# A change to a kernel

A Trainium2 kernel in raw Bass. Each change is traced through the code before it is run; then its result is given, and at the end why.

## The inputs

From the reference program:

~~~python
kernel_name = 'mk_gnn_preln_d2_gnn_r64_a2e471'
~~~

The reference program's inputs, by name, type and shape:

~~~text
x: float32 [100000, 128]
src: int32 [50000]
dst: int32 [50000]
edge_attr_20: float32 [50000, 20]
edge_weight: float32 [50000]
L0_gnn_W_l: float32 [128, 128]
L0_gnn_b_l: float32 [128]
L0_gnn_W_r: float32 [128, 128]
L0_gnn_b_r: float32 [128]
L0_gnn_att: float32 [4, 32]
L0_gnn_bias: float32 [128]
L1_gnn_W_in2f: float32 [128, 128]
L1_gnn_Wf1: float32 [20, 128]
L1_gnn_bf1: float32 [128]
L1_gnn_Wf2: float32 [128, 128]
L1_gnn_bf2: float32 [128]
L1_gnn_Wo1: float32 [128, 128]
L1_gnn_bo1: float32 [128]
L1_gnn_Wo2: float32 [128, 128]
L1_gnn_bo2: float32 [128]
~~~

## The kernel

This version passes the check below. Parts that the changes do not touch are left out, as marked.

~~~python
from contextlib import ExitStack
import concourse.bass as bass
from concourse import mybir
P = 128
F = 128
HEADS = 4
HC = F // HEADS
TILES = 4
C = TILES * P
J = 16
GROUP = J * P
QUADS = J // 4
J_ACT = J - 2
RX = 4
# ... lines 15 to 18 left out
PRE = 8
EARLY = (1, 1)
DEPTH = 24
GSEM = 4
PACK = 7
PR = 32
LAG = 12
LEAD = 4
# ... lines 27 to 33 stand in the diff
ACT = mybir.ActivationFunctionType
F32 = mybir.dt.float32
BF16 = mybir.dt.bfloat16
I32 = mybir.dt.int32
def turn(k, u):
    return k + u // 2 + 1
def gnn(nc, x, src, dst, edge_attr, edge_weight, W_l, b_l, W_r, b_r, att, bias,
        W_in, Wf1, bf1, Wf2, bf2, Wo1, bo1, Wo2, bo2, out):
    N = x.shape[0]
    E = src.shape[0]
    RBF = edge_attr.shape[1]
    NC = -(-E // C)
    NC += NC % 2
    NG = -(-N // GROUP)
    FULL = E // C
    REST = E - FULL * C
    assert NG == NC // 2 and NC % PACK == 0
    assert REST and NC == FULL + 1 and NC < P and NC >= 6 and NG >= 4
# ... lines 52 to 63 left out
    stage_dram = nc.dram_tensor("stage_dram", (STAGED, 2, P, TILES * F), F32).ap()
    with ExitStack() as ctx:
# ... lines 66 to 73 left out
        bank = [ctx.enter_context(nc.psum_tensor(f"bank{i}", [P, 512], F32)) for i in range(8)]
# ... lines 75 to 95 left out
        clear_rows = N + C - (NG - 1) * GROUP
        staged = [DEPTH + (2 * i + 1) * (NC - DEPTH) // (2 * STAGED) for i in range(STAGED)]
# ... lines 98 to 101 left out
        def landed(t):
            return 128 * sum(u not in staged for u in range(t % GSEM, t + 1, GSEM))
        zero = sb("zero", [P, clear_rows])
        ones = sb("ones", [P, 1], BF16)
        def stat(name, n, rings):
            return [{"six": sb(f"{name}_six{i}", [P, n, 6]),
                     "sum": sb(f"{name}_sum{i}", [P, n]),
# ... lines 109 to 129 left out
        a_hd = [sb(f"a_hd{i}", [P, C]) for i in range(LAG + 1)]
# ... lines 131 to 134 left out
        a_gate = sb("a_gate", [P, C])
        a_pv = sb("a_pv", [P, C])
        a_o = two("a_o", [P, C])
        a_xo = [sb(f"a_xo{i}", [P, TILES * F]) for i in range(4)]
# ... lines 139 to 212 left out
        a_xs = [sb(f"a_xs{i}", [P, TILES * F]) for i in range(DEPTH)]
        a_xd = [sb(f"a_xd{i}", [P, TILES * F]) for i in range(9)]
        with ExitStack() as place:
            f_pre = [place.enter_context(nc.sbuf_tensor(f"f_pre{i}", [P, J * F], F32)) for i in range(PRE - RX)] + d_x
        a_xd += [sb(f"a_xd{i}", [P, TILES * F]) for i in range(len(a_xd), DEPTH)]
        load_first = sem("load_first"); load_const = sem("load_const"); pool_setup = sem("pool_setup")
        load_raw = sem("load_raw"); load_weight = sem("load_weight")
        pool_step = sem("pool_step"); sync_step = sem("sync_step")
# ... lines 221 to 231 left out
        cleared = sem("cleared"); early_scattered = sems("early_scattered"); end_stored = sems("end_stored")
# ... lines 233 to 243 left out
        weighted = sem("weighted"); sum_scan = sem("sum_scan"); out_turned = sem("out_turned")
        x1_ready = sem("x1_ready")
        b_x_ld = sems("b_x_ld"); b_fa_ld = sems("b_fa_ld"); b_goes_ld = sems("b_goes_ld"); b_w_ld = sems("b_w_ld")
        b_src_ld = sems("b_src_ld"); sidx_ld = sems("sidx_ld"); b_col_ld = sems("b_col_ld")
        x1_scattered = sems("x1_scattered"); added = sems("added")
# ... lines 249 to 259 left out
        f_x1_ld = sems("f_x1_ld", RX); f_sum_ld = sems("f_sum_ld", RX); out_stored = sems("out_stored", RN)
        f_turned = sem("f_turned"); f_abs = sem("f_abs")
        f_exp = sem("f_exp"); f_ln = sem("f_ln"); f_s = sem("f_s"); f_y = sem("f_y"); f_out = sem("f_out")
        N_FIRST = 7
        N_CONST = 8
        N_RAW = 9
        in_slot = [len(range(i, NG, RN)) for i in range(RN)]
        HALF = NC // 2
# ... lines 268 to 276 stand in the diff
            start = g * GROUP if not isinstance(g, int) or g < NG - 1 else N - GROUP
            return a[bass.ds(start, GROUP), :].rearrange("(p j) f -> p (j f)", p=P)
        block = ctx.enter_context(nc.Block())
        @block.sync
        def _(sp):
            def const(tile, a, loaded=load_const):
                sp.dma_start(tile, a).then_inc(loaded, 16)
            def load(g, slot):
# ... lines 285 to 306 left out
            with sp.Fori(0, ROUNDS) as m:
# ... lines 308 to 310 left out
            for g in range(ROUNDS * RX, NG):
                if g == NG - 1:
                    sp.wait_ge(x1_stored[(g - 1) % RN], 16 * QUADS * in_slot[(g - 1) % RN])
                store(g, g % RX)
                if g + RX < NG:
# ... lines 316 to 319 left out
            def clear(k):
                if isinstance(k, int) and k == NG - 1:
# ... lines 322 to 325 left out
            def pack_rows(b):
                s = b % 2
                if b >= 2:
                    sp.wait_ge(rows_dve, by_dve(b - 2, "dec"))
                    sp.sem_inc(sync_step, 1)
# ... lines 331 to 334 left out
            def step_a(t):
                if t % PACK == 2 and t < NC:
                    pack_rows(t // PACK)
                c = t - LAG + 1
                if 0 <= c < NC:
                    if c >= 2:
                        sp.wait_ge(weighted, c - 1)
                        sp.sem_inc(sync_step, 1)
                    if c % PACK == 0:
                        sp.wait_ge(rows_dve, by_dve(c // PACK, "beta"))
                        sp.sem_inc(sync_step, 1)
                        sp.dma_start(beta_dram[c // PACK, :, :], p_beta[:, :]).then_inc(beta_stored, 16)
                        sp.wait_ge(beta_stored, 16 * (c // PACK + 1))
                        sp.sem_inc(sync_step, 1)
# ... lines 349 to 352 left out
                c = t - LAG - 1
                if 0 <= c < NC:
                    sp.wait_ge(x1_ready, c + 1)
                    if c >= 2:
                        sp.wait_ge(end_stored[c % 2], 16 * (c // 2))
                    sp.sem_inc(sync_step, 1)
                    sp.dma_start(x1_end_dram[c:c + 1, :, :].rearrange("o p f -> (o p) f"),
                                 a_xo[c % 4][:, :]).then_inc(end_stored[c % 2], 16)
                if t % 2 and t < NC:
                    clear(t // 2)
                if t + DEPTH - LAG - 2 in staged:
                    g = t + DEPTH - LAG - 2
                    i = staged.index(g)
                    if i:
                        sp.wait_ge(stage_loaded, 32 * i)
                        sp.sem_inc(sync_step, 1)
                    for sent in (weighted, x1_ready):
                        sp.wait_ge(sent, g - DEPTH + 1)
                        sp.sem_inc(sync_step, 1)
                    sp.dma_start(a_xs[g % DEPTH][:, :], stage_dram[i, 0, :, :]).then_inc(stage_loaded, 16)
                    sp.dma_start(a_xd[g % DEPTH][:, :], stage_dram[i, 1, :, :]).then_inc(stage_loaded, 16)
            for i in range(RN):
                sp.wait_ge(x1_stored[i], 16 * QUADS * in_slot[i])
                sp.sem_inc(sync_step, 1)
            sp.wait_ge(stage_stored, 32 * STAGED)
            sp.sem_inc(sync_step, 1)
            sp.dma_start(whole[:, :], whole_dram.rearrange("n o -> o n").broadcast_to([PR, NC])).then_inc(whole_loaded, 16)
            for t in range(NC + LAG + 2):
# ... lines 381 to 389 stand in the diff
                    sp.wait_ge(b_y_ready, t - 1)
                    sp.sem_inc(sync_step, 1)
                    sp.wait_ge(b_masked, t - 1)
                    sp.sem_inc(sync_step, 1)
                    sp.wait_ge(b_xo_ready, t - 1)
# ... lines 395 to 402 stand in the diff
                    sp.wait_ge(b_fa_turned, t - 1)
# ... lines 404 to 414 stand in the diff
                sp.dma_start(b_goes[s][:, :], goes_dram[bass.ds(NC - 1 - t, 1), :].broadcast_to([P, C])).then_inc(b_goes_ld[s], 16)
                sp.dma_start(b_w[s][:, :], weight_dram[bass.ds(NC - 1 - t, 1), :].broadcast_to([P, C])).then_inc(b_w_ld[s], 16)
                if t0 >= 2:
                    sp.wait_ge(b_at_ready, t - 1)
                    sp.sem_inc(sync_step, 1)
                sp.dma_start(b_src[s][:, :], src_dram[bass.ds(NC - 1 - t, 1), :].broadcast_to([P, C])).then_inc(b_src_ld[s], 16)
                sp.dma_start(b_col[s][:, :], columns[:, bass.ds(8 * (NC - 1 - t), 8)]).then_inc(b_col_ld[s], 16)
# ... lines 422 to 434 stand in the diff
                sp.dma_start(d_x[slot][:, :], node_rows(x1_dram, g)).then_inc(f_x1_ld[slot], 16)
            def step_f(g, slot, more=True):
                if more or g + RX < NG:
                    sp.wait_ge(f_turned, QUADS * g + QUADS)
                    load_sums(g + RX, slot)
                if not isinstance(g, int) or PRE <= g + RX - 1 < NG:
                    load_x1(g + RX - 1, (slot - 1) % RX)
# ... lines 442 to 446 left out
            for s in range(2):
                sp.wait_ge(added[s], 64 * HALF)
# ... lines 449 to 452 left out
            with sp.Fori(PRE // RX, ROUNDS) as m:
                for i in range(RX):
                    step_f(m * RX + i, i)
            for g in range(ROUNDS * RX, NG):
                if g == NG - 1:
# ... lines 458 to 462 left out
        def _(pool):
# ... lines 464 to 508 left out
            pool.sem_inc(pool_step, 1)
            pool.dma_start(weight_dram, weight_f[0:NC, :]).then_inc(store_setup, 16)
            pool.wait_ge(keep_ready, 5)
            pool.sem_inc(pool_step, 1)
# ... lines 513 to 522 left out
            def gather_src(t, h):
                if h == 0:
                    if t >= GSEM:
                        pool.wait_ge(gathered[t % GSEM], landed(t - GSEM))
                        pool.sem_inc(pool_step, 1)
                    if t >= DEPTH:
                        pool.wait_ge(weighted, t - DEPTH + 1)
                        pool.sem_inc(pool_step, 1)
                for j in (2 * h, 2 * h + 1):
                    pool.indirect_dma_start(a_xs[t % DEPTH][:, j * F:(j + 1) * F], None, x, column(t, j)).then_inc(gathered[t % GSEM], 16)
            def gather_dst(t, h):
                if h == 0 and t >= DEPTH:
                    pool.wait_ge(x1_ready, t - DEPTH + 1)
                    pool.sem_inc(pool_step, 1)
                for j in (2 * h, 2 * h + 1):
                    pool.indirect_dma_start(a_xd[t % DEPTH][:, j * F:(j + 1) * F], None, x, column(t, TILES + j)).then_inc(gathered[t % GSEM], 16)
            def early_scatters(t):
# ... lines 540 to 548 stand in the diff
                slot = DEPTH - 1 - i % SPARE
                if j == 0 and i >= SPARE:
                    pool.wait_ge(stage_stored, 32 * (i - SPARE + 1))
                    pool.sem_inc(pool_step, 1)
                for rows, n in ((a_xs, 0), (a_xd, TILES)):
                    pool.indirect_dma_start(rows[slot][:, j * F:(j + 1) * F], None, x, column(staged[i], n + j)).then_inc(stage_gathered[i % 2], 16)
                if j == TILES - 1 and i >= 1:
                    store_stage(i - 1)
            def store_stage(i):
                pool.wait_ge(stage_gathered[i % 2], 128 * (i // 2 + 1))
                if i >= 1:
                    pool.wait_ge(stage_stored, 32 * i)
                pool.sem_inc(pool_step, 1)
                for n, rows in enumerate((a_xs, a_xd)):
                    pool.dma_start(stage_dram[i, n, :, :], rows[DEPTH - 1 - i % SPARE][:, :]).then_inc(stage_stored, 16)
# ... lines 564 to 570 stand in the diff
                    store_stage(STAGED - 1)
                gather(t, h)
            for i in range(RN):
                pool.wait_ge(x1_stored[i], 16 * QUADS * in_slot[i])
                pool.sem_inc(pool_step, 1)
            pool.wait_ge(stage_stored, 32 * STAGED)
            pool.sem_inc(pool_step, 1)
            for t in range(FIRST, DEPTH):
# ... lines 579 to 581 left out
            rest = [(gather, t, h) for t in range(DEPTH, NC) if t not in staged for gather in (gather_src, gather_dst) for h in range(2)]
            done = 0
            for t in range(NC):
                early_scatters(t)
                until = min(len(rest), -(-len(rest) * (t + 1) // (NC - LAG - 6)))
                for gather, g, h in rest[done:until]:
                    gather(g, h)
                done = max(done, until)
            pool.wait_ge(cleared, 16 * NG)
            def scatters(k, u):
                s = u % 2
                pool.wait_ge(sidx_ld[s], 16 * turn(k, u))
                pool.wait_ge(b_xo_ready, 2 * k + u + 1)
                pool.sem_inc(pool_step, 1)
                for j in range(EARLY[1 - s], TILES):
                    pool.indirect_dma_start(x1_dram, bass.IndirectOffsetOnAxis(ap=sidx[s][:, j:j + 1], axis=0),
                                            b_xo[s][:, j * F:(j + 1) * F], None,
                                            bounds_check=bound, oob_is_err=False).then_inc(x1_scattered[s], 16)
            def adds(k, u, first=False):
                s = u % 2
                pool.wait_ge(b_at_ready, 2 * k + u + 1)
                pool.wait_ge(b_sum_ready, 2 * k + u + 1)
                if not first:
                    pool.wait_ge(added[1 - s], 64 * turn(k, u - 1))
                pool.sem_inc(pool_step, 1)
# ... lines 607 to 617 stand in the diff
            for u in range(2):
                adds(HALF, u - 2)
        def statistics(dve, st, n, six_done, sumdif_done, sq_done, var_done, at, count):
            dve.wait_ge(six_done, count)
            dve.tensor_tensor(st["sum"][:, 0:n], st["six"][:, 0:n, 1], st["six"][:, 0:n, 4], ALU.add)
            dve.tensor_tensor(st["sq"][:, 0:n], st["six"][:, 0:n, 2], st["six"][:, 0:n, 5], ALU.add)
            dve.tensor_tensor(st["dif"][:, 0:n], st["six"][:, 0:n, 1], st["six"][:, 0:n, 4], ALU.subtract).then_inc(sumdif_done, 1)
            dve.wait_ge(sumdif_done, count)
# ... lines 626 to 628 left out
            dve.tensor_tensor(st["var"][:, 0:n], st["sq"][:, 0:n], st["sq2"][:, 0:n], ALU.add).then_inc(var_done, 1)
# ... lines 630 to 634 left out
        def shifts(dve, st, n, rstd_done, shift_done, count):
            dve.wait_ge(rstd_done, count)
            dve.scalar_tensor_tensor(out=st["shift"][:, 0:n], in0=st["sum"][:, 0:n], scalar=-0.5, in1=st["rstd"][:, 0:n],
# ... lines 638 to 640 left out
        def _(dve):
# ... lines 642 to 646 left out
            def output_bias():
                dve.wait_ge(load_first, 16 * N_FIRST)
                dve.wait_ge(pool_setup, 2)
                dve.tensor_scalar(bo1_all[:, :], ident[:, :], 0.0, cols[:, 5:6], ALU.mult, ALU.add)
                dve.tensor_scalar(cols[:, 6:7], cols[:, 5:6], -1.0, None, ALU.mult).then_inc(weights_ready, 1)
                dve.wait_ge(index_turned, 1)
                for j in range(TILES):
                    dve.tensor_tensor(bo_row[:, j * F:(j + 1) * F], bo2_all[:, :], bank[7][:, 0:F], ALU.add)
                link(dve.tensor_tensor(part3[:, 0, 0:F], rows3[:, 0:F], rows3[:, F:2 * F], ALU.add))
                link(dve.tensor_tensor(part3[:, 0, F:2 * F], bo_row[0:3, 0:F], part3[:, 0, 0:F], ALU.add))
# ... lines 657 to 661 left out
                link(dve.scalar_tensor_tensor(out=sel3[:, 1, :], in0=part3b[:, 1, :], scalar=ident[0:3, 1:2], in1=sel3[:, 0, :],
                                              op0=ALU.mult, op1=ALU.add))
                link(dve.scalar_tensor_tensor(out=sel3[:, 0, :], in0=part3[:, 2, :], scalar=ident[0:3, 2:3], in1=sel3[:, 1, :],
                                              op0=ALU.mult, op1=ALU.add))
# ... lines 666 to 668 left out
            def edge_lists():
# ... lines 670 to 675 left out
                dve.scalar_tensor_tensor(out=scatter_f[:, :], in0=goes_f[:, :], scalar=float(SKIP), in1=rawf[:, 1, :],
                                         op0=ALU.mult, op1=ALU.add).then_inc(keep_ready, 1)
# ... lines 678 to 683 left out
                dve.tensor_scalar(last_b[:, 0:C], last_f[:, :], -1.0, FAR, ALU.add, ALU.mult)
                dve.tensor_scalar(last_b[:, C:C + 1], whole_f[:, :], -FAR, None, ALU.mult).then_inc(keep_ready, 1)
            def edge_weights():
# ... lines 687 to 691 left out
                dve.tensor_tensor(wlr[:, :], wl[:, :], wr[:, :], ALU.add)
# ... lines 693 to 702 left out
                dve.tensor_reduce(p_own0[:, 0:HEADS], parts_of.rearrange("p c h -> p h c"), mybir.AxisListType.X, ALU.add)
                link(dve.tensor_reduce(p_own0[:, 8:8 + PACK], parts_of, mybir.AxisListType.X, ALU.add))
# ... lines 705 to 707 left out
                dve.tensor_tensor(cols[:, 3:4], cols[:, 1:2], cols[:, 2:3], ALU.add).then_inc(weights_ready, 1)
            def index_columns():
# ... lines 710 to 721 left out
                for j in range(TILES):
                    last = dve.tensor_scalar(columns[:, :].rearrange("p (c i) -> p i c", i=8)[:, 4 + j, :],
                                             columns[:, :].rearrange("p (c i) -> p i c", i=8)[:, j, :],
                                             -1.0, dump[:, j:j + 1], ALU.mult, ALU.add)
# ... lines 726 to 733 left out
            def x1_d(g, slot, m, q):
                dve.wait_ge(d_mm, QUADS * g + q + 1)
                if q == 0 and not (isinstance(g, int) and g < RN):
                    dve.wait_ge(x1_stored[slot % RN], 16 * QUADS * (RX // RN * m + slot // RN))
                dve.tensor_tensor(d_x1[slot % RN][:, q * 512:(q + 1) * 512], bank[6 + q % 2][:, :],
                                  d_x[slot][:, q * 512:(q + 1) * 512], ALU.add).then_inc(d_x1_ready, 1)
            def statistics_d(g, slot):
                if not (isinstance(g, int) and g < 2):
# ... lines 742 to 744 left out
            def step_d(g, slot, m, front=True, back=True, back2=True, ahead=True):
# ... lines 746 to 748 left out
                if front:
# ... lines 750 to 753 left out
                if front:
                    dve.wait_ge(d_shift, g + 1)
                    if not (isinstance(g, int) and g < RN):
                        dve.wait_ge(d_turned, QUADS * (g - 1))
                    for j in range(J_ACT, J):
                        last = dve.tensor_scalar(d_n[slot % RN][:, j * F:(j + 1) * F], d_x[slot][:, j * F:(j + 1) * F],
                                                 st["rstd"][:, j:j + 1], st["shift"][:, j:j + 1], ALU.mult, ALU.add)
                    last.then_inc(d_norm_dve, 1)
                if ahead:
                    sums_d(g + 1, *after, 0)
                if back:
                    x1_d(g - 1, *before, 0)
                if ahead:
                    sums_d(g + 1, *after, 1)
                if back:
                    x1_d(g - 1, *before, 1)
                if ahead:
                    statistics_d(g + 1, after[0])
                if back:
                    x1_d(g - 1, *before, 2)
# ... lines 774 to 780 stand in the diff
            with dve.Fori(1, 1 + ROUNDS) as m:
                for i in range(RX):
                    step_d(m * RX + i, i, m)
            for g in range((1 + ROUNDS) * RX, NG + 1):
                step_d(g, g % RX, g // RX, front=g < NG, ahead=g < NG - 1)
            x1_d(NG - 1, (NG - 1) % RX, (NG - 1) // RX, 3)
            def row(ins, b, n):
                ins.then_inc(rows_dve, 1)
                dve.wait_ge(rows_dve, 20 * b + n)
            def sums_a(t):
# ... lines 791 to 796 left out
                for j in range(TILES):
                    dve.bn_stats(st["six"][:, n + j, :], a_xs[t % DEPTH][:, j * F:(j + 1) * F])
                for j in range(TILES):
                    last = dve.bn_stats(st["six"][:, n + TILES + j, :], a_xd[t % DEPTH][:, j * F:(j + 1) * F])
                if t % 2:
                    last.then_inc(six, 1)
            def tails(b):
# ... lines 804 to 806 left out
                row(dve.tensor_tensor(p_tail[:, 0:C], p_score[:, :], p_last[b % 2][:, 0:C], ALU.add), b, 1)
                row(dve.tensor_reduce(p_col[:, 0:1], p_tail[:, :], mybir.AxisListType.X, ALU.max), b, 2)
                dve.tensor_scalar(p_col[:, 1:2], p_col[:, 0:1], -1.0, None, ALU.mult).then_inc(rows_dve, 1)
            def tail_sums(b):
                dve.wait_ge(rows_act, by_act(b, "tail"))
                dve.tensor_reduce(p_col[:, 2:3], p_tail[:, :], mybir.AxisListType.X, ALU.add).then_inc(rows_dve, 1)
            def tail_logs(b):
                dve.wait_ge(rows_act, by_act(b, "log"))
                row(dve.tensor_tensor(p_col[:, 4:5], p_col[:, 3:4], p_col[:, 0:1], ALU.add), b, 5)
# ... lines 816 to 831 left out
            def carry_den(b):
                dve.wait_ge(rows_act, by_act(b, "ratio"))
                row(dve.tensor_tensor(p_own[:, 0:PACK], p_exp[:, 0:PACK], whole[:, PACK * b:PACK * b + PACK], ALU.mult), b, 10)
                dve.tensor_tensor_scan(p_den[:, 0:PACK], p_own[:, 0:PACK], p_exp[:, 8:8 + PACK], 1.0, ALU.mult, ALU.add).then_inc(rows_dve, 1)
            def carry_in(b):
                dve.wait_ge(rows_act, by_act(b, "lse"))
                row(dve.tensor_tensor(p_lse[b % 2][:, 1:PACK + 1], p_den[:, 0:PACK], p_max[:, 1:PACK + 1], ALU.add), b, 12)
                row(dve.tensor_tensor(p_own[:, 0:PACK], p_lse[b % 2][:, 0:PACK], own_col[:, 0:PACK], ALU.mult), b, 13)
                row(dve.tensor_reduce(p_col[:, 5:6], p_own[:, 0:PACK], mybir.AxisListType.X, ALU.add), b, 14)
# ... lines 841 to 844 left out
            def run_den(b):
# ... lines 846 to 850 left out
                dve.tensor_tensor_scan(p_run[:, 0:C], p_dec[:, :], p_tail[:, 0:C], 0.0, ALU.mult, ALU.add).then_inc(rows_dve, 1)
# ... lines 852 to 857 left out
            def step_a(t):
                c = t - LAG
                back = 0 <= c < NC
                front = t < NC
# ... lines 862 to 864 left out
                if front:
# ... lines 866 to 869 left out
                    dve.tensor_tensor(a_dif[:, :], a_hd[t % (LAG + 1)][:, :], bank[0][:, :], ALU.subtract).then_inc(differed, 1)
# ... lines 871 to 878 left out
                if front:
                    dve.wait_ge(v_copied, t + 1)
                    if t >= 1:
                        dve.wait_ge(score_mm, t)
                    dve.scalar_tensor_tensor(out=a_u[:, :], in0=bank[2][:, :], scalar=cols[:, 3:4], in1=a_xs[t % DEPTH][:, :],
                                             op0=ALU.add, op1=ALU.max).then_inc(edge_max, 1)
                if back:
# ... lines 886 to 901 stand in the diff
                    carry_max(b)
                if packed and phase == 2:
                    carry_in(b)
                    run_max(b)
                if packed and phase == 3:
                    run_den(b)
                if t + LEAD < NC:
                    sums_a(t + LEAD)
# ... lines 910 to 921 stand in the diff
            for t in range(LEAD):
                sums_a(t)
                if t % 2:
                    statistics(dve, stat_e[t // 2], 4 * TILES, six, sumdif, sq, var, t // 2, t // 2 + 1)
# ... lines 926 to 936 stand in the diff
                last = dve.memset(padded[:, :, RBF:RBF + 1], 1.0)
            last.then_inc(ones_set, 1)
            def sums_b(k, u, t0):
                s = u % 2
                dve.wait_ge(b_x_ld[s], 32 * turn(k, u))
                if t0 >= 2:
                    dve.wait_ge(b_norm, 2 * k + u - 1)
# ... lines 944 to 949 left out
            def mask_b(k, u):
# ... lines 951 to 956 left out
                dve.scalar_tensor_tensor(out=st["shift"][:, 0:TILES], in0=st["sum"][:, 0:TILES], scalar=-0.5, in1=st["sq"][:, 0:TILES],
                                         op0=ALU.mult, op1=ALU.mult).then_inc(b_shift, 1)
            def step_b(k, u, t0, ahead=True, front=True, mid=True, back=True):
# ... lines 960 to 962 left out
                if mid:
                    dve.wait_ge(b_hf, t)
                    dve.wait_ge(b_goes_ld[o], 16 * turn(k, u - 1))
                    dve.tensor_tensor_scan(b_fill[o][:, ::-1], b_goes[o][:, ::-1], bank[3][:, ::-1],
                                           0.0 if t0 == 1 else b_fill[s][:, 0:1], ALU.mult, ALU.add).then_inc(b_fill_ready, 1)
                    dve.wait_ge(b_filter, t)
                    dve.wait_ge(b_w_ld[o], 16 * turn(k, u - 1))
                    dve.scalar_tensor_tensor(out=b_t[:, :], in0=bank[4][:, :], scalar=cols[:, 4:5], in1=b_w[o][:, :],
                                             op0=ALU.add, op1=ALU.mult).then_inc(b_t_ready, 1)
                    dve.wait_ge(b_fill_ready, t)
                    dve.wait_ge(b_t_ready, t)
                    if t0 >= 2:
                        dve.wait_ge(b_msg_turned, t - 1)
                    dve.tensor_tensor(b_msg[:, :], b_fill[o][:, :], b_t[:, :], ALU.mult).then_inc(b_msg_ready, 1)
                if ahead:
                    sums_b(k, u + 1, t0 + 1)
                if front:
                    dve.wait_ge(b_ln_done, t + 1)
                    dve.scalar_tensor_tensor(out=b_s1[:, :], in0=bank[1][:, :], scalar=0.0, in1=b_ln[:, :],
                                             op0=ALU.max, op1=ALU.add).then_inc(b_s1_ready, 1)
                if mid:
                    dve.wait_ge(b_part1, t)
                    dve.tensor_tensor(b_rest[:, :], bank[5][:, :], b_rows[o][:, 0, :], ALU.subtract).then_inc(b_rest1, 1)
                if ahead:
                    mask_b(k, u + 1)
                if back:
# ... lines 989 to 992 left out
                    if t0 >= 4:
                        dve.wait_ge(added[s], 64 * turn(k, u - 4))
                    dve.tensor_tensor(b_at[s][:, :], b_dup[:, :], b_col[s][:, 0:TILES], ALU.add).then_inc(b_at_ready, 1)
                if mid:
                    dve.wait_ge(b_src_ld[o], 16 * turn(k, u - 1))
                    dve.wait_ge(b_col_ld[o], 16 * turn(k, u - 1))
                    if t0 >= 3:
# ... lines 1000 to 1006 left out
                    if t0 >= 2:
# ... lines 1008 to 1014 left out
            for u in range(4):
                step_b(0, u, u, mid=u >= 1, back=u >= 2)
            with dve.Fori(2, HALF - 1) as k:
                for u in range(2):
                    step_b(k, u, 4 + u)
            step_b(HALF - 1, 0, 4)
            step_b(HALF - 1, 1, 5, ahead=False)
            step_b(HALF, 0, 4, ahead=False, front=False)
            step_b(HALF, 1, 5, ahead=False, front=False, mid=False)
            def f_ssp(c, q, c0):
# ... lines 1025 to 1027 left out
                dve.scalar_tensor_tensor(out=f_ssp_out[q][:, :], in0=bank[q][:, :], scalar=cols[:, 6:7],
                                         in1=f_ln_out[q % 2][:, :], op0=ALU.max, op1=ALU.add).then_inc(f_s, 1)
            def f_rows(c, q, slot, m, c0):
                rows = d_x[slot]
                dve.wait_ge(f_y, c + 1)
                if isinstance(c, int) and c < QUADS * PRE:
# ... lines 1034 to 1036 left out
                elif q == 0:
# ... lines 1038 to 1040 left out
                dve.tensor_tensor(d_x1[slot % RN][:, q * 512:(q + 1) * 512], bank[4 + q][:, :],
                                  rows[:, q * 512:(q + 1) * 512], ALU.add).then_inc(f_out, 1)
            def f_group(g, slot, m, g0):
                for q in range(QUADS):
# ... lines 1045 to 1047 left out
                    elif g0:
# ... lines 1049 to 1051 left out
            with dve.Fori(1 + PRE // RX, 1 + ROUNDS) as m:
                for i in range(RX):
                    f_group(m * RX + i, i, m, RX)
            for g in range((1 + ROUNDS) * RX, NG):
                f_group(g, g % RX, g // RX, g)
            for n in (3, 2, 1):
                f_rows(QUADS * NG - n, QUADS - n, (NG - 1) % RX, (NG - 1) // RX, QUADS * NG - n)
        @block.scalar
        def _(act):
            act.preload_act_table_set("natural_log_exp_and_others")
            def step_d(g, slot, front=True, back=True, ahead=True):
                if front:
                    act.wait_ge(d_shift, g + 1)
                    if not (isinstance(g, int) and g < RN):
                        act.wait_ge(d_turned, QUADS * (g - 1))
                for q in range(QUADS):
                    if back:
                        c = QUADS * (g - 1) + q
                        act.wait_ge(d_turned, c + 1)
                        if not (isinstance(c, int) and c < 2):
                            act.wait_ge(d_mm, c - 1)
                        act.activation(turned[q % 2][:, :], bank[q][:, :], ACT.Relu).then_inc(d_relu, 1)
                    if front:
# ... lines 1075 to 1078 left out
                if ahead:
                    if not (isinstance(g, int) and g < 1):
# ... lines 1081 to 1083 left out
            for g in range(RX):
                step_d(g, g, back=g > 0)
            with act.Fori(1, 1 + ROUNDS) as m:
                for i in range(RX):
                    step_d(m * RX + i, i)
            for g in range((1 + ROUNDS) * RX, NG + 1):
                step_d(g, g % RX, front=g < NG, ahead=g < NG - 1)
# ... lines 1091 to 1093 left out
            def norms_dst(t):
                if t >= 1:
                    act.wait_ge(turned_dst, t)
                for j in range(TILES):
                    last = norm_tile(a_nd, a_xd[t % DEPTH], stat_e[t // 2 % 2], t % 2 * 2 * TILES + TILES + j, j)
                last.then_inc(norm_dst, 1)
            def norms_src(t):
# ... lines 1101 to 1103 left out
                for j in range(TILES):
                    last = norm_tile(a_ns, a_xs[t % DEPTH], stat_e[t // 2 % 2], t % 2 * 2 * TILES + j, j)
                last.then_inc(norm_src, 1)
            def step_a(t):
                front = t < NC
                ahead = t + 1 < NC
# ... lines 1110 to 1112 left out
                if front:
                    act.wait_ge(turned_dst, t + 1)
                    if t >= LAG + 1:
                        act.wait_ge(based, t - LAG)
                    act.activation(a_hd[t % (LAG + 1)][:, :], bank[1][:, :], ACT.Relu).then_inc(h_dst, 1)
# ... lines 1118 to 1120 left out
                if packed and phase == 1:
                    act.wait_ge(rows_dve, by_dve(b, "sum"))
# ... lines 1123 to 1135 left out
                if ahead:
                    norms_src(t + 1)
                if front:
# ... lines 1139 to 1143 left out
                    act.activation(a_xs[t % DEPTH][:, :], bank[3][:, :], ACT.Copy).then_inc(v_copied, 1)
# ... lines 1145 to 1158 left out
                if ahead:
# ... lines 1160 to 1166 left out
            norms_dst(0)
            for t in range(NC + PACK):
                step_a(t)
            def softplus(z, ab, ex, ln, z_done, abs_done, exp_done, ln_done, count, bias=0.0, between=lambda: None):
                act.wait_ge(z_done, count)
                act.activation(ab[:, :], z[:, :], ACT.Abs, bias=bias).then_inc(abs_done, 1)
                between()
                act.wait_ge(abs_done, count)
# ... lines 1175 to 1187 stand in the diff
                    act.wait_ge(b_turned, t)
                for j in range(TILES):
# ... lines 1190 to 1196 stand in the diff
                if front:
                    act.wait_ge(b_fa_turned, t + 1)
                    if t0 >= 1:
                        act.wait_ge(b_z1, t)
                    act.activation(b_f[:, :], bank[0][:, 0:P], ACT.Copy).then_inc(b_f_ready, 1)
                    act.wait_ge(b_turned, t + 1)
                    if t0 >= 1:
                        act.wait_ge(b_hf, t)
                    act.activation(b_h[:, :], bank[2][:, :], ACT.Copy).then_inc(b_h_ready, 1)
                    if t0 >= 1:
                        act.wait_ge(b_s1_ready, t)
                    softplus(bank[1], b_abs, b_exp, b_ln, b_z1, b_abs_done, b_exp_done, b_ln_done, t + 1)
                if mid:
                    act.wait_ge(b_msg_turned, t)
                    if t0 >= 3:
                        act.wait_ge(b_summed, t - 2)
                    act.activation(b_rows[o][:, 0, :], bank[5][:, :], ACT.Copy).then_inc(b_part1, 1)
                if ahead:
                    inverse_deviation(act, stat_e[o], TILES, b_var, b_logv, b_rstd, t + 2)
                if mid:
                    act.wait_ge(b_rest1, t)
                    act.activation(b_rows[o][:, 1, :], b_rest[:, :], ACT.Copy).then_inc(b_part2, 1)
                if back:
                    act.wait_ge(b_summed, t - 1)
                    if t0 >= 4:
# ... lines 1222 to 1234 stand in the diff
            step_b(HALF - 1, 1, 5, ahead=False)
            step_b(HALF, 0, 4, ahead=False, front=False)
            step_b(HALF, 1, 5, ahead=False, front=False, mid=False)
            def f_abs_of(c, q):
                act.wait_ge(f_turned, c + 1)
                act.activation(f_abs_out[q % 2][:, :], bank[q][:, :], ACT.Abs, bias=cols[:, 5:6]).then_inc(f_abs, 1)
            def f_network(c, q, c0, ahead=True):
                act.wait_ge(f_abs, c + 1)
                act.activation(f_exp_out[q % 2][:, :], f_abs_out[q % 2][:, :], ACT.Exp, scale=-1.0).then_inc(f_exp, 1)
                if ahead:
# ... lines 1245 to 1252 left out
            with act.Fori(1, NG - 1) as g:
                for q in range(QUADS):
                    f_network(QUADS * g + q, q, QUADS + q)
            for q in range(QUADS):
                f_network(QUADS * (NG - 1) + q, q, QUADS + q, ahead=q < QUADS - 1)
        @block.tensor
        def _(pe):
# ... lines 1260 to 1265 left out
            def output_bias():
# ... lines 1267 to 1274 left out
            def turn_lists():
                pe.wait_ge(keep_ready, 3)
                turn_list(0, bank[4])
                turn_list(1, bank[5])
            def turn_last_list():
                pe.wait_ge(index_ready, 1)
                turn_list(2, bank[4])
            def d_turn(g, slot, q):
# ... lines 1283 to 1286 left out
                if not (isinstance(c, int) and c < QUADS):
                    pe.wait_ge(d_relu, c - 3)
                turn_tiles(bank[q], d_n[slot % RN][:, q * 512:(q + 1) * 512]).then_inc(d_turned, 1)
            def d_multiply(g, q):
                c = QUADS * g + q
                to = bank[6 + q % 2]
                if not (isinstance(c, int) and c < 2):
# ... lines 1294 to 1299 left out
                last.then_inc(d_mm, 1)
            def step_d(g, slot, front=True, back=True):
                for q in range(QUADS):
                    if back:
                        d_multiply(g - 1, q)
                    if front:
                        d_turn(g, slot, q)
            for g in range(RX):
# ... lines 1308 to 1316 stand in the diff
            for g in range((1 + ROUNDS) * RX, NG + 1):
                step_d(g, g % RX, front=g < NG)
            pe.wait_ge(weights_ready, 2)
            pe.wait_ge(load_const, 16 * N_CONST)
            def turn_src(t):
                pe.wait_ge(norm_src, t + 1)
                turn_tiles(bank[0], a_ns).then_inc(turned_src, 1)
# ... lines 1324 to 1326 left out
            def step_a(t):
                front = t < NC
                ahead = t + 1 < NC
                c = t - LAG
                back = 0 <= c < NC
                if back:
                    hd = a_hd[c % (LAG + 1)]
                    to = bank[6 + c % 2]
                    if c >= 2:
                        pe.wait_ge(x1_ready, c - 1)
# ... lines 1337 to 1340 left out
                if front:
                    hd = a_hd[t % (LAG + 1)]
# ... lines 1343 to 1348 left out
                if ahead:
# ... lines 1350 to 1353 left out
                if front:
# ... lines 1355 to 1362 left out
                    pe.matmul(to, neg_att[:, mine], a_xs[t % DEPTH][:, :], start=False, stop=False)
                    pe.wait_ge(edge_max, t + 1)
                    pe.matmul(to, att_relu[:, mine], a_u[:, :], start=False, stop=(n == PACK - 1)).then_inc(score_mm, 1)
                if ahead:
                    turn_dst(t + 1)
                if back:
                    pe.wait_ge(sum_scan, c + 1)
# ... lines 1370 to 1372 left out
                    last.then_inc(out_turned, 1)
            turn_src(0)
            turn_dst(0)
            for t in range(NC + LAG):
                step_a(t)
            def step_b(k, u, t0, front=True, mid=True, back=True):
                s = u % 2
                t = 2 * k + u
                if front:
                    pe.wait_ge(b_fa_ld[s], 16 * turn(k, u))
                    if t0 >= 1:
# ... lines 1384 to 1386 left out
                    if t0 >= 1:
# ... lines 1388 to 1390 left out
                    if t0 >= 1:
# ... lines 1392 to 1396 left out
                    if t0 >= 1:
                        pe.wait_ge(b_fill_ready, t)
                    pe.matmul(bank[3][:, :], win[:, :], b_h[:, :], start=True, stop=True).then_inc(b_hf, 1)
                if mid:
                    pe.wait_ge(b_msg_ready, t)
                    if t0 >= 2:
# ... lines 1403 to 1407 left out
                if back:
                    pe.wait_ge(b_before_ready, t - 1)
                    if t0 >= 3:
# ... lines 1411 to 1417 left out
                    if t0 >= 3:
# ... lines 1419 to 1426 left out
                if front:
                    pe.wait_ge(b_s1_ready, t + 1)
                    if t0 >= 1:
# ... lines 1430 to 1433 left out
            for u in range(4):
                step_b(0, u, u, mid=u >= 1, back=u >= 2)
            with pe.Fori(2, HALF) as k:
                for u in range(2):
                    step_b(k, u, 4 + u)
            step_b(HALF, 0, 4, front=False)
            step_b(HALF, 1, 5, front=False, mid=False)
# ... lines 1441 to 1462 left out
            with pe.Fori(1, 1 + ROUNDS) as m:
                for i in range(RX):
                    f_group(m * RX + i, i, m, RX)
            for g in range((1 + ROUNDS) * RX, NG):
                f_group(g, g % RX, g // RX, g)
            c = QUADS * NG
# ... lines 1469 to 1488 left out
~~~

## The check

Each version is built for the chip and then run in the instruction-level simulator with its race detector on. The run must end, and the outputs must be finite and agree with the reference within bounds. A version can fail by a data race, a semaphore race, a deadlock, NaN or inf, wrong values, a read of memory that it has not written, or a refusal by the build. The simulator fills memory that was never written with NaN and refuses most reads of bytes that still belong to an earlier tile.

## Change 1, to the kernel above

~~~diff
--- before.py
+++ after.py
@@ -27,7 +27,8 @@
 FAR = 1e30
 BY_DVE = {"max": 3, "sum": 4, "own": 6, "dif": 9, "den": 11, "q": 17, "dec": 18, "scan": 19, "beta": 20}
 BY_ACT = {"score": 1, "tail": 2, "log": 3, "ratio": 4, "lse": 5, "down": 6, "abs": 7, "decayed": 8, "up": 9, "den_log": 10, "rec": 11}
-STAGED = 18
+STAGED = 21
+WHOLE = 18
 FIRST = 18
 SPARE = DEPTH - FIRST
 ALU = mybir.AluOpType
@@ -268,9 +269,16 @@
         bound = N - 1
         ROUNDS = (NG - 1 - RX) // RX
         BATCH = PRE // RX
+        assert WHOLE % 2 == 0 and WHOLE >= 6
         assert J == 4 * TILES and PRE % RX == 0 and PRE + RX < ROUNDS * RX
+        def early_of(c):
+            return TILES if c >= NC - WHOLE else EARLY[c % 2]
+        def early_upto(c):
+            return sum(early_of(i) for i in range(c % 2, c + 1, 2))
         def early(s):
             return EARLY[s] * F
+        def scatters_of(k, u, later):
+            return 2 * k + u >= WHOLE if isinstance(k, int) else later
         def late(s):
             return 16 * (TILES - EARLY[1 - s])
         def node_rows(a, g):
@@ -381,9 +389,9 @@
                 step_a(t)
             for s in range(2):
                 sp.wait_ge(end_stored[s], 16 * HALF)
-                sp.wait_ge(early_scattered[s], 16 * EARLY[s] * HALF)
+                sp.wait_ge(early_scattered[s], 16 * early_upto(NC - 2 + s))
             sp.wait_ge(index_ready, 4)
-            def load_rows_b(k, u, t0):
+            def load_rows_b(k, u, t0, later=True):
                 s = u % 2
                 t = 2 * k + u
                 if t0 >= 2:
@@ -395,8 +403,11 @@
                     sp.sem_inc(sync_step, 1)
                 sp.dma_start(b_x[s][:, :], x1_end_dram[bass.ds(NC - 1 - t, 1), :, :].rearrange("o p f -> (o p) f")).then_inc(b_x_ld[s], 16)
                 sp.dma_start(b_end[s][:, :], ends[:, bass.ds(TILES * (NC - 1 - t), TILES)]).then_inc(b_x_ld[s], 16)
-                if t0 >= 2:
-                    sp.wait_ge(x1_scattered[s], late(s) * turn(k, u - 2))
+                if scatters_of(k, u - 2, later):
+                    sp.wait_ge(x1_scattered[s], late(s) * (turn(k, u - 2) - WHOLE // 2))
+                    sp.sem_inc(sync_step, 1)
+                elif t0 >= 2:
+                    sp.wait_ge(sidx_ld[s], 16 * turn(k, u - 2))
                     sp.sem_inc(sync_step, 1)
                 sp.dma_start(sidx[s][:, :], index[:, bass.ds(12 * (NC - 1 - t) + 8, 4)]).then_inc(sidx_ld[s], 16)
                 if t0 >= 2:
@@ -404,11 +415,11 @@
                     sp.sem_inc(sync_step, 1)
                 sp.dma_start(b_fa[s][:, :].rearrange("p (j r) -> p j r", j=TILES)[:, :, 0:RBF],
                              attr_dram[bass.ds((NC - 1 - t) * C, C), :].rearrange("(j p) r -> p j r", p=P)).then_inc(b_fa_ld[s], 16)
-            def step_b(k, u, t0, ahead=True):
+            def step_b(k, u, t0, ahead=True, later=True):
                 s = u % 2
                 t = 2 * k + u
                 if ahead:
-                    load_rows_b(k, u + 1, t0 + 1)
+                    load_rows_b(k, u + 1, t0 + 1, later)
                 if t0 >= 2:
                     sp.wait_ge(b_msg_ready, t - 1)
                     sp.sem_inc(sync_step, 1)
@@ -422,13 +433,18 @@
             load_rows_b(0, 0, 0)
             for u in range(4):
                 step_b(0, u, u)
-            with sp.Fori(2, HALF - 1) as k:
+            with sp.Fori(2, WHOLE // 2) as k:
+                for u in range(2):
+                    step_b(k, u, 4 + u, later=False)
+            for u in range(2):
+                step_b(WHOLE // 2, u, 4 + u)
+            with sp.Fori(WHOLE // 2 + 1, HALF - 1) as k:
                 for u in range(2):
                     step_b(k, u, 4 + u)
             step_b(HALF - 1, 0, 4)
             step_b(HALF - 1, 1, 5, ahead=False)
             for s in range(2):
-                sp.wait_ge(x1_scattered[s], late(s) * HALF)
+                sp.wait_ge(x1_scattered[s], late(s) * (HALF - WHOLE // 2))
             def load_sums(g, slot):
                 sp.dma_start(f_sums[slot][:, :], node_rows(sum_dram, g)).then_inc(f_sum_ld[slot], 16)
             def load_x1(g, slot):
@@ -540,9 +556,9 @@
                 s = t % 2
                 pool.wait_ge(x1_ready, t + 1)
                 if t >= 2:
-                    pool.wait_ge(early_scattered[s], 16 * EARLY[s] * (t // 2))
+                    pool.wait_ge(early_scattered[s], 16 * early_upto(t - 2))
                 pool.sem_inc(pool_step, 1)
-                for j in range(EARLY[s]):
+                for j in range(early_of(t)):
                     pool.indirect_dma_start(x1_dram, column(t, 2 * TILES + j), a_xo[t % 4][:, j * F:(j + 1) * F], None,
                                             bounds_check=bound, oob_is_err=False).then_inc(early_scattered[s], 16)
             def gather_stage(i, j):
@@ -564,7 +580,7 @@
             ahead = [(gather_stage, i, j) for i in range(STAGED) for j in range(TILES)]
             ahead += [(gather, t, h) for t in range(FIRST) for gather in (gather_src, gather_dst) for h in range(2)]
             for n, (gather, t, h) in enumerate(ahead):
-                done = QUADS * (RX + 1) + n * QUADS * (NG - RX - 3) // len(ahead)
+                done = QUADS * (RX - 1) + n * QUADS * (NG - RX - 1) // len(ahead)
                 pool.wait_ge(d_x1_ready, done)
                 pool.sem_inc(pool_step, 1)
                 if n == TILES * STAGED:
@@ -607,11 +623,12 @@
                 for j in range(TILES):
                     pool.indirect_dma_start(sum_dram, bass.IndirectOffsetOnAxis(ap=b_at[s][:, j:j + 1], axis=0),
                                             b_sum[s][:, j * F:(j + 1) * F], None, compute_op=ALU.add).then_inc(added[s], 16)
-            for u in range(4):
-                scatters(0, u)
-                if u >= 2:
-                    adds(0, u - 2, first=u == 2)
-            with pool.Fori(2, HALF) as k:
+            for u in range(2, 4):
+                adds(0, u - 2, first=u == 2)
+            with pool.Fori(2, WHOLE // 2) as k:
+                for u in range(2):
+                    adds(k, u - 2)
+            with pool.Fori(WHOLE // 2, HALF) as k:
                 for u in range(2):
                     scatters(k, u)
                     adds(k, u - 2)
@@ -774,7 +791,7 @@
             sums_d(0, 0, 0, 0)
             sums_d(0, 0, 0, 1)
             statistics_d(0, 0)
-            beside = (output_bias, edge_lists, edge_weights, index_columns)
+            beside = (output_bias, edge_lists, index_columns, edge_weights)
             for g in range(RX):
                 step_d(g, g, 0, back=g > 0, back2=g > 1)
                 beside[g]()
@@ -886,16 +903,24 @@
                     s = c % 2
                     dve.wait_ge(spread[s], 64 * (c // 2 + 1))
                     dve.wait_ge(keep_loaded[s], 16 * (c // 2 + 1))
+                    if c >= 1:
+                        dve.wait_ge(sum_scan, c)
                     dve.scalar_tensor_tensor(out=a_gate[:, :], in0=a_beta[s][:, :], scalar=-1.0, in1=a_keep[s][:, :],
                                              op0=ALU.add, op1=ALU.mult)
                     dve.tensor_tensor(a_pv[:, :], a_beta[s][:, :], a_xs[c % DEPTH][:, :], ALU.mult).then_inc(weighted, 1)
                     dve.wait_ge(weighted, c + 1)
-                    if c >= 1:
-                        dve.wait_ge(sum_scan, c)
                     if c >= 2:
                         dve.wait_ge(out_turned, c - 1)
                     dve.tensor_tensor_scan(a_o[s][:, :], a_gate[:, :], a_pv[:, :], a_o[1 - s][:, C - 1:C] if c else 0.0,
                                            ALU.mult, ALU.add).then_inc(sum_scan, 1)
+                c = t - LAG - 1
+                if 0 <= c < NC:
+                    s = c % 2
+                    dve.wait_ge(out_turned, c + 1)
+                    if c >= 4:
+                        dve.wait_ge(end_stored[s], 16 * ((c - 4) // 2 + 1))
+                        dve.wait_ge(early_scattered[s], 16 * early_upto(c - 4))
+                    dve.tensor_tensor(a_xo[c % 4][:, :], bank[6 + s][:, :], a_xd[c % DEPTH][:, :], ALU.add).then_inc(x1_ready, 1)
                 if packed and phase == 0:
                     tail_sums(b)
                 if packed and phase == 1:
@@ -910,12 +935,6 @@
                 if t % 2 == 0 and t + 4 <= NC:
                     pair = (t + 2) // 2
                     shifts(dve, stat_e[pair % 2], 4 * TILES, rstd, shift, pair + 1)
-                if back:
-                    dve.wait_ge(out_turned, c + 1)
-                    if c >= 4:
-                        dve.wait_ge(end_stored[s], 16 * ((c - 4) // 2 + 1))
-                        dve.wait_ge(early_scattered[s], 16 * EARLY[s] * ((c - 4) // 2 + 1))
-                    dve.tensor_tensor(a_xo[c % 4][:, :], bank[6 + c % 2][:, :], a_xd[c % DEPTH][:, :], ALU.add).then_inc(x1_ready, 1)
                 if t % 2 and t + LEAD < NC:
                     pair = (t + LEAD) // 2
                     statistics(dve, stat_e[pair % 2], 4 * TILES, six, sumdif, sq, var, pair, pair + 1)
@@ -926,11 +945,11 @@
             shifts(dve, stat_e[0], 4 * TILES, rstd, shift, 1)
             for i in range(RN):
                 dve.wait_ge(x1_stored[i], 16 * QUADS * in_slot[i])
-            for t in range(NC + LAG):
+            for t in range(NC + LAG + 1):
                 step_a(t)
             for s in range(2):
                 dve.wait_ge(end_stored[s], 16 * HALF)
-                dve.wait_ge(early_scattered[s], 16 * EARLY[s] * HALF)
+                dve.wait_ge(early_scattered[s], 16 * early_upto(NC - 2 + s))
             for i in range(2):
                 padded = b_fa[i][:, :].rearrange("p (j r) -> p j r", j=TILES)
                 dve.memset(padded[:, :, RBF + 1:32], 0.0)
@@ -1175,13 +1194,13 @@
                 act.activation(ex[:, :], ab[:, :], ACT.Exp, scale=-1.0).then_inc(exp_done, 1)
                 act.wait_ge(exp_done, count)
                 act.activation(ln[:, :], ex[:, :], ACT.Ln, scale=0.5, bias=0.5).then_inc(ln_done, 1)
-            def norms_b(k, u, t0):
+            def norms_b(k, u, t0, later=True):
                 s = u % 2
                 t = 2 * k + u
                 st = stat_e[s]
                 act.wait_ge(b_x_ld[s], 32 * turn(k, u))
-                if t0 >= 2:
-                    act.wait_ge(x1_scattered[s], late(s) * turn(k, u - 2))
+                if scatters_of(k, u - 2, later):
+                    act.wait_ge(x1_scattered[s], late(s) * (turn(k, u - 2) - WHOLE // 2))
                 act.activation(b_xo[s][:, early(1 - s):], b_x[s][:, early(1 - s):], ACT.Copy).then_inc(b_xo_ready, 1)
                 act.wait_ge(b_shift, t + 1)
                 if t0 >= 1:
@@ -1190,7 +1209,7 @@
                     last = act.activation(b_n[:, j * F:(j + 1) * F], b_y[s][:, j * F:(j + 1) * F], ACT.Relu,
                                           scale=st["sq"][:, j:j + 1], bias=st["shift"][:, j:j + 1])
                 last.then_inc(b_norm, 1)
-            def step_b(k, u, t0, ahead=True, front=True, mid=True, back=True):
+            def step_b(k, u, t0, ahead=True, front=True, mid=True, back=True, later=True):
                 s = u % 2
                 o = 1 - s
                 t = 2 * k + u
@@ -1222,13 +1241,18 @@
                         act.wait_ge(added[s], 64 * turn(k, u - 4))
                     act.activation(b_sum[s][:, :], bank[6][:, :], ACT.Copy).then_inc(b_sum_ready, 1)
                 if ahead:
-                    norms_b(k, u + 1, t0 + 1)
+                    norms_b(k, u + 1, t0 + 1, later)
             act.wait_ge(ones_set, 1)
             inverse_deviation(act, stat_e[0], TILES, b_var, b_logv, b_rstd, 1)
             norms_b(0, 0, 0)
             for u in range(4):
                 step_b(0, u, u, mid=u >= 1, back=u >= 2)
-            with act.Fori(2, HALF - 1) as k:
+            with act.Fori(2, WHOLE // 2) as k:
+                for u in range(2):
+                    step_b(k, u, 4 + u, later=False)
+            for u in range(2):
+                step_b(WHOLE // 2, u, 4 + u)
+            with act.Fori(WHOLE // 2 + 1, HALF - 1) as k:
                 for u in range(2):
                     step_b(k, u, 4 + u)
             step_b(HALF - 1, 0, 4)
@@ -1308,9 +1332,10 @@
                 step_d(g, g, back=g > 0)
                 if g == 0:
                     output_bias()
+                if g == 1:
+                    turn_lists()
                 if g == 2:
-                    turn_lists()
-            turn_last_list()
+                    turn_last_list()
             with pe.Fori(1, 1 + ROUNDS) as m:
                 for i in range(RX):
                     step_d(m * RX + i, i)
~~~

### Trace

1. Hunks in order.
   - Constants: `STAGED` 18→21; new `WHOLE = 18`.
   - Helpers `early_of`, `early_upto`, `scatters_of`, and an assert.
   - SP, entry to phase b: `early_scattered` totals.
   - SP, `load_rows_b`: wait before reloading `sidx[s]`; `later` flag; loop split at `WHOLE//2`; final `x1_scattered` totals.
   - Pool: `early_scatters` count; staging pace on `d_x1_ready`; late scatters dropped for t < 18.
   - DVE: `beside` order; `sum_scan` wait earlier; the `a_xo` add (banks 6/7, `x1_ready`) moves one iteration later; loop one trip longer; totals.
   - ACT: `norms_b` waits, loop split.
   - PE: `turn_lists` and `turn_last_list` one group earlier (banks 4, 5).

2. Sizes. `NC` is a multiple of 14 and below 128, and `NG == NC // 2`. The assert `PRE + RX < ROUNDS * RX` gives ROUNDS ≥ 4, so NG ≥ 21. NC = 98, NG = HALF = 49 serves as the worked case.

3. Staging. `staged[i] = 24 + (2i+1)*74//42` gives 25, 29, 32, ..., 96, all distinct. Slots are `23 - i % 6`. For i = 6 Pool waits `stage_stored` 32, which is store 0. Stores issued by then reach i-2 = 4, so the wait is reachable. The last store fires at n = 84 = `TILES * STAGED`, and the later waits use `32 * STAGED`. `stage_dram` is sized by `STAGED`, in DRAM. Were NC 42, 21 entries could not be distinct in 18 chunks; nothing printed suggests that size, but it stays a residual doubt.

4. Staged reloads. SP at step t loads g = t+10 after `weighted` and `x1_ready` reach g-23, that is chunk t-14. The new DVE order makes chunk t-14 ready in iteration t-1. DVE consumes g in `sums_a` at iteration g-4 = t+6. No cycle.

5. Early counts. For NC = 98, chunks 80..97 send four tiles, the others one. Even parity: 40·1 + 9·4 = 76 DMAs, 1216 increments. `early_upto(NC - 2 + s)` sums exactly that parity. In Pool, chunk t first waits `early_upto(t - 2)`, so two chunks of one parity are never in flight on one semaphore. DVE's wait of `early_upto(c - 4)` before overwriting `a_xo[c % 4]` cannot be met by chunk c-2's increments, since those are issued only after c-4 is complete. Tile j uses `column(t, 2 * TILES + j)`, the same eight-to-eleven range `sidx` takes from `index`.

6. Which late scatters vanish? Phase b at t handles chunk NC-1-t, so t = 0..17 are chunks 97..80, exactly those with four early tiles. Pool's loops: adds for t = 0,1; `Fori(2, 9)` adds t = 2..15; `Fori(9, 49)` scatters t = 18..97 and adds t = 16..95; the tail adds 96, 97. Every add and every remaining scatter occurs once.

7. `sidx` on SP. t = 16: the wait is `sidx_ld[0]` ≥ 16·8, load t = 14. t = 18 is issued from register k = 8, `later=False`: wait 16·turn(8,0) = 144, load t = 16. t = 19 from `step_b(9, 0)`: 17 ≥ 18 is false, wait 144 on parity 1. t = 20 from `step_b(9, 1)`: 18 ≥ 18, wait `late(0) * (10 - 9)`, one scatter set. k = 10, register, `later=True`: t-2 = 19, wait late·1. Pool at t = 18 waits `sidx_ld[0]` 160, ten loads. Last: HALF-9 = 40 sets per parity, matching t = 18..97. Counts close.

8. `b_xo` without the scatter wait. For t < 18 nobody reads `b_xo`. Is the ACT rewrite at t ordered after that at t-2? SP reloads `b_x[s]` only after `sp.wait_ge(b_xo_ready, t - 1)`, and ACT waits that load through `b_x_ld[s]`; so the t-2 write has completed. At t = 20 ACT waits scatter 18. ACT's loop split, `Fori(2, 9)`, 9, `Fori(10, 48)`, 48, skips no k.

9. DVE reorder. At iteration t the new block adds chunk c = t-13, waiting `out_turned` c+1, which PE posts at the end of its step t-1 after scan c in DVE iteration t-1. PE step t for chunk c' = t-12 writes `bank[6 + c' % 2]`; DVE reads the other bank. PE step t+1 reuses DVE's bank after `pe.wait_ge(x1_ready, c' )`, which includes chunk c'-1. So no bank conflict, as the Trainium skill's PSUM page demands between TensorE writes and VectorE reads.

10. Could the later add deadlock? PE step t opens by waiting `x1_ready` c'-1, chunk c'-2, added in DVE iteration t-1, which needs PE only through step t-1. SP step t waits chunk t-13, after it has issued the beta row for chunk t-11, needed in DVE iteration t+1. The final trip t = NC+LAG adds chunk NC-1; `front` and `back` are false there. The reassigned `c` and `s` are not used in the printed lines after it.

11. Gather supply. Reaching `x1_ready` of chunk t requires `sums_a` only through t+16, as before, because the add now precedes `sums_a` in its iteration. Nonstaged chunks: 53, so 212 gathers over 80 trips, 2.65 per trip. t = 8 needs g = 24: 22 issued. Near the end, t = 81 needs g = 97: trips 0..80 have issued all 212. In the middle, t = 40 needs about 0.716·33 = 24 chunks; 106 gathers give 26.5. Conversely trip 0 issues three for g = 24, needing `x1_ready` 1, already met. No cycle.

12. `a_gate` and scan. `sum_scan` ≥ c now comes before `a_gate` and `a_pv` are overwritten, so it strengthens write-after-read; the carry `a_o[1 - s]` remains after that wait. `weighted` c+1 still guards the scan inputs. Moving it adds no cycle: scan c-1 is earlier on DVE.

13. Setup order. DVE now runs `edge_lists` after group 1, `index_columns` after 2, `edge_weights` after 3. PE turns lists 0 and 1 after step 1 and list 2 after step 2. DVE `step_d(1)` needs `d_mm` up to 3, from PE `step_d(1)`, already past. DVE `step_d(2)` needs PE step 2, ahead of `turn_last_list`. Banks 4/5 are outside 0..3 and 6/7 of phase d. Does `index_columns` read anything `edge_weights` writes? Lines 687–721 are partly left out; what is printed shows weights and partition factors on one side, `columns` and `dump` on the other.

14. Pace. The first threshold drops to 12, reached by `x1_d` of group 2, quarter 3. The end-of-loop `x1_d(NG - 1, ..., 3)` shows the last quarter trails by two steps, so 12 falls in `step_d(4)`, after all four `beside` bodies. The largest threshold stays below 12 + 4(NG-5) = 4NG-8, reachable.

15. Weighing. Counts, slot reuse, bank order and wait cycles all close. The riskiest new access is the unwaited `b_xo` rewrite, closed by `sp.wait_ge(b_xo_ready, t - 1)` ahead of the `b_x` reload. Doubt remains over the unprinted setup bodies and the exact NC. The forecast is a pass.

Verdict before the run: it passes the check (chance of passing: 82 in 100).

### Result

The version passed the check. It also gave the right result on a Trainium2 chip.

## Why change 1 passed

A near version failed with a data race:

~~~text
RaceCondition: Single-core race (core 0)
WRITE(a_gate) without proper synchronization with prior op READ(a_gate) which is DVE instruction #3417, but this WRITE is only synchronized with DVE instructions through #3416.
[cut]
~~~

From that version to this one:

~~~diff
--- before.py
+++ after.py
@@ -406,4 +406,7 @@
                 if scatters_of(k, u - 2, later):
                     sp.wait_ge(x1_scattered[s], late(s) * (turn(k, u - 2) - WHOLE // 2))
+                    sp.sem_inc(sync_step, 1)
+                elif t0 >= 2:
+                    sp.wait_ge(sidx_ld[s], 16 * turn(k, u - 2))
                     sp.sem_inc(sync_step, 1)
                 sp.dma_start(sidx[s][:, :], index[:, bass.ds(12 * (NC - 1 - t) + 8, 4)]).then_inc(sidx_ld[s], 16)
@@ -901,10 +904,10 @@
                     dve.wait_ge(spread[s], 64 * (c // 2 + 1))
                     dve.wait_ge(keep_loaded[s], 16 * (c // 2 + 1))
+                    if c >= 1:
+                        dve.wait_ge(sum_scan, c)
                     dve.scalar_tensor_tensor(out=a_gate[:, :], in0=a_beta[s][:, :], scalar=-1.0, in1=a_keep[s][:, :],
                                              op0=ALU.add, op1=ALU.mult)
                     dve.tensor_tensor(a_pv[:, :], a_beta[s][:, :], a_xs[c % DEPTH][:, :], ALU.mult).then_inc(weighted, 1)
                     dve.wait_ge(weighted, c + 1)
-                    if c >= 1:
-                        dve.wait_ge(sum_scan, c)
                     if c >= 2:
                         dve.wait_ge(out_turned, c - 1)
~~~

The place most easily broken is the write of `a_gate` for chunk c, because the scan of chunk c-1 reads the same single buffer on the same engine. Before the change, the add into `a_xo` stood late in the same iteration, behind `dve.wait_ge(out_turned, c + 1)`. PE posts that only after `pe.wait_ge(sum_scan, c + 1)`, so the scan was known complete before the next `a_gate` write. The change moves that add to the next iteration, behind the `a_gate` write, so this cover is lost; while `front` is true the wait for `v_copied` t+1 still implies it through PE and ACT, but from t = 103 on nothing else gives it.

`if c >= 1: dve.wait_ge(sum_scan, c)`, now ahead of the write, restores it, for `a_pv` as well.

The near version had this wait after `dve.wait_ge(weighted, c + 1)`, too late. The other lines that differ, the `sidx_ld` wait on SP, do not touch `a_gate` or the DVE stream. Its message names a READ of `a_gate` by DVE instruction #3417, with synchronization only through #3416. In the printed lines only the scan reads `a_gate`, so #3417 is the scan; #3416 is then likely the `a_pv` product, whose `weighted` increment had been waited for.

The deciding rule, from the message, is that a DVE write after an earlier DVE read needs observed completion; program order does not count. The Trainium skill's VectorE page says that program order does not make a same-engine read-after-write safe; it gives no measurement of a write after a read, so here the message is the evidence. What the near version does on a chip: not run.

The trace in hindsight. The deciding step is 12, which quotes the right wait and the right pair of accesses. Its false words are "it strengthens write-after-read": the passing kernel already had that order through `out_turned` c+1, and the moved add removes this path, so in the last iterations the wait replaces lost cover. Steps 9 and 10 followed the moved add for banks and cycles, and did not list the scan order that went with it.

The recounted numbers hold: 1216 increments, 40 scatter sets per parity, 212 gathers, 22 issued before the wait at t = 8.

Step 2's NC = 98 was assumed; steps 8 and 13 leaned on left-out lines. The result settles the doubts over setup order and over NC = 42 for the checked input.

To carry over. When a change moves a block later on a VectorE queue, list which same-engine buffer reuses its waits covered indirectly through another engine, and check that each write over a single buffer still follows a wait on the last reader's completion.
